# Griffin recurrent block with gated MLP, then a layer-normalised feed-forward block

A Trainium2 kernel in raw Bass, and a series of changes to it. Each change is traced through the code, then its result is given.

The kernel takes 4 × 1024 tokens in eight chunks of T = 512, and one period runs the feed-forward work of chunk `c` beside the convolution, gates and scan of chunk `after(c)`. Matrix products run on TensorE as three FP32R products of high and low parts. ScalarE does activations and rounds high parts, VectorE computes low remainders, taps, scan and sums, Pool normalises tokens and rounds units, and the sync queue moves `x`, weights and output. Order between engines comes from named semaphores that only rise, and `at` turns a chunk and a per-chunk count into the value to wait for. The `raw` weight buffer leaves its scope before `units_hi` and `units_lo` are allocated, so these reuse its bytes once the weights are split.

## The inputs

The reference program's inputs, by name, type and shape:

~~~text
L0_attn_x: float32 [4, 1024, 256]
L0_attn_norm1_w: float32 [256]
L0_attn_Wx: float32 [256, 256]
L0_attn_Wy: float32 [256, 256]
L0_attn_conv_w: float32 [4, 256]
L0_attn_conv_b: float32 [256]
L0_attn_Wi: float32 [256, 256]
L0_attn_Wa: float32 [256, 256]
L0_attn_lam: float32 [256]
L0_attn_Wo: float32 [256, 256]
L0_attn_norm2_w: float32 [256]
L0_attn_Wg: float32 [256, 1024]
L0_attn_Wu: float32 [256, 1024]
L0_attn_Wd: float32 [1024, 256]
L0_ffn_W1: float32 [256, 1024]
L0_ffn_b1: float32 [1024]
L0_ffn_W2: float32 [1024, 256]
L0_ffn_b2: float32 [256]
~~~

## The kernel

This version passes the check below.

~~~python
from contextlib import ExitStack
import concourse.bass as bass
from concourse import mybir
FP32 = mybir.dt.float32
FP32R = mybir.dt.float32r
ACT = mybir.ActivationFunctionType
ALU = mybir.AluOpType
P = 128
T = 512
TT = T // P
TAPS = 4
LOOKBACK = TAPS - 1
RMS_EPS = 1e-6
LN_EPS = 1e-5
C_CONST = 8.0
GATE_FLOOR = 1e-12
RING = 4
DMA = 16
def at(chunk, per_chunk, n):
    pair, k = chunk
    return pair * (2 * per_chunk) + (k * per_chunk + n)
def before(chunk):
    pair, k = chunk
    return pair, k - 1
def after(chunk):
    pair, k = chunk
    return pair, k + 1
def griffin_mlp_kernel(nc, x, norm1_w, Wx, Wy, conv_w, conv_b, Wi, Wa, lam, Wo, norm2_w, Wg, Wu, Wd,
                       W1, b1, W2, b2, out):
    B, S, D = x.shape
    H = Wg.shape[1]
    KD = D // P
    KH = H // P
    PAIRS = TT // 2
    CHUNKS = B * S // T
    assert S == 2 * T and KD == 2 and 2 * D == T and KH == 2 * RING
    x_dram = x.rearrange("b s d -> (b s) d").rearrange("(c t p) d -> c p t d", t=TT, p=P)
    out_dram = out.rearrange("b s d -> (b s) d").rearrange("(c t p) d -> c p t d", t=2, p=P)
    ctx = ExitStack()
    with ctx:
        def sb(name, shape, dt=FP32):
            return ctx.enter_context(nc.sbuf_tensor(name, shape, dt))
        def sem(name):
            return ctx.enter_context(nc.semaphore(name))
        dram = {"x": Wx, "y": Wy, "a": Wa, "i": Wi, "o": Wo, "g": Wg, "u": Wu, "d": Wd, "1": W1, "2": W2}
        w_hi, w_lo = {}, {}
        for n, w in dram.items():
            w_hi[n] = sb(f"w_{n}_hi", [P, w.shape[0] // P, w.shape[1]], FP32R)
            w_lo[n] = sb(f"w_{n}_lo", [P, w.shape[0] // P, w.shape[1]], FP32R)
        VECS = {"n1": 0, "cb": 2, "lam": 4, "n2": 6, "cw": 8, "b1": 16}
        NV = 16 + KH
        vec_rows = sb("vec_rows", [NV, P])
        vecs = sb("vecs", [P, NV])
        ident = sb("ident", [P, P])
        b2_rows = sb("b2_rows", [P, D])
        minus_half = sb("minus_half", [P, TT])
        half_c = sb("half_c", [P, KD])
        sp = sb("sp", [P, 5, KD])
        xs = [sb(f"xs{i}", [P, TT, D]) for i in range(2)]
        normed = sb("normed", [P, TT, D])
        h1 = sb("h1", [P, TT, D])
        row = sb("row", [P, TT, D])
        ss1 = sb("ss1", [P, TT])
        ss2 = sb("ss2", [P, TT])
        rstd1 = sb("rstd1", [P, TT])
        rstd2 = sb("rstd2", [P, TT])
        ln_stats = sb("ln_stats", [P, TT, 6])
        ln_mv = sb("ln_mv", [P, TT, 2])
        ln_rstd = sb("ln_rstd", [P, TT])
        tT_hi = sb("tT_hi", [P, KD, T], FP32R)
        tT_lo = sb("tT_lo", [P, KD, T], FP32R)
        mT_hi = sb("mT_hi", [P, KD, T], FP32R)
        mT_lo = sb("mT_lo", [P, KD, T], FP32R)
        uT_hi = sb("uT_hi", [P, KD, T], FP32R)
        uT_lo = sb("uT_lo", [P, KD, T], FP32R)
        xv = sb("xv", [P, KD, LOOKBACK + T])
        xb = sb("xb", [P, KD, T])
        decay = sb("decay", [P, KD, T])
        inp = sb("inp", [P, KD, T])
        gy = sb("gy", [P, KD, T])
        xtail = sb("xtail", [P, KD, LOOKBACK])
        h_last = sb("h_last", [P, KD])
        ring = sb("ring", [P, RING, T])
        psum = [ctx.enter_context(nc.psum_tensor(f"psum{i}", [P, T], FP32)) for i in range(8)]
        def vec(name, m):
            return vecs[:, VECS[name] + m:VECS[name] + m + 1]
        vecs_loaded = sem("vecs_loaded")
        b2_loaded = sem("b2_loaded")
        w_loaded = {n: sem(f"w_{n}_loaded") for n in dram}
        hi_split = {n: sem(f"w_{n}_hi_split") for n in dram}
        lo_split = {n: sem(f"w_{n}_lo_split") for n in dram}
        ident_zero = sem("ident_zero")
        ident_ready = sem("ident_ready")
        consts_ready = sem("consts_ready")
        vecs_transposed = sem("vecs_transposed")
        vecs_ready = sem("vecs_ready")
        lam_step = sem("lam_step")
        lam_abs = sem("lam_abs")
        lam_exp = sem("lam_exp")
        x_loaded = [sem(f"x_loaded{i}") for i in range(2)]
        out_stored = sem("out_stored")
        x_squared = sem("x_squared")
        rms1_ms = sem("rms1_ms")
        rms1_rstd = sem("rms1_rstd")
        t_ready = sem("t_ready")
        tT_done = sem("tT_done")
        tT_hi_ready = sem("tT_hi_ready")
        tT_lo_ready = sem("tT_lo_ready")
        wx_done = sem("wx_done")
        xhead_ready = sem("xhead_ready")
        xraw_ready = sem("xraw_ready")
        xtail_saved = sem("xtail_saved")
        tap_done = sem("tap_done")
        taps_added = sem("taps_added")
        xb_hi_ready = sem("xb_hi_ready")
        xb_lo_ready = sem("xb_lo_ready")
        wa_done = sem("wa_done")
        wi_done = sem("wi_done")
        wy_done = sem("wy_done")
        tanh_a_ready = sem("tanh_a_ready")
        tanh_i_ready = sem("tanh_i_ready")
        a_ready = sem("a_ready")
        a_squared = sem("a_squared")
        gate_room = sem("gate_room")
        gate_ready = sem("gate_ready")
        ix_ready = sem("ix_ready")
        b_ready = sem("b_ready")
        h_ready = sem("h_ready")
        h_saved = sem("h_saved")
        gy_ready = sem("gy_ready")
        hy_ready = sem("hy_ready")
        hy_hi_ready = sem("hy_hi_ready")
        hy_lo_ready = sem("hy_lo_ready")
        wo_done = sem("wo_done")
        h1_ready = sem("h1_ready")
        h1_squared = sem("h1_squared")
        rms2_ms = sem("rms2_ms")
        rms2_rstd = sem("rms2_rstd")
        u_ready = sem("u_ready")
        xh_ready = sem("xh_ready")
        uT_done = sem("uT_done")
        uT_hi_ready = sem("uT_hi_ready")
        uT_lo_ready = sem("uT_lo_ready")
        gate_done = sem("gate_done")
        up_done = sem("up_done")
        gelu_ready = sem("gelu_ready")
        gu_ready = sem("gu_ready")
        gu_hi_ready = sem("gu_hi_ready")
        gu_lo_ready = sem("gu_lo_ready")
        wd_done = sem("wd_done")
        s1_ready = sem("s1_ready")
        x1_ready = sem("x1_ready")
        x1T_done = sem("x1T_done")
        x1T_hi_ready = sem("x1T_hi_ready")
        x1T_lo_ready = sem("x1T_lo_ready")
        b2_added = sem("b2_added")
        w1_done = sem("w1_done")
        relu_ready = sem("relu_ready")
        hid_hi_ready = sem("hid_hi_ready")
        hid_lo_ready = sem("hid_lo_ready")
        w2_done = sem("w2_done")
        s2_ready = sem("s2_ready")
        out_ready = sem("out_ready")
        pool_carried = sem("pool_carried")
        dve_carried = sem("dve_carried")
        bn_done = [sem(f"bn{i}_done") for i in (1, 2)]
        mv_done = [sem(f"mv{i}_done") for i in (1, 2)]
        ve_done = [sem(f"ve{i}_done") for i in (1, 2)]
        ln_rstd_ready = [sem(f"ln{i}_rstd_ready") for i in (1, 2)]
        with nc.sbuf_tensor("raw_weights", [P, 4, KD * H], FP32) as raw:
            pass
        units_hi = sb("units_hi", [P, KH, T], FP32R)
        units_lo = sb("units_lo", [P, KH, T], FP32R)
        DD = KD * D
        raw_of = {
            "x": raw[:, 0, 0:DD], "y": raw[:, 0, DD:2 * DD], "a": raw[:, 0, 2 * DD:3 * DD],
            "i": raw[:, 0, 3 * DD:4 * DD], "o": row[:, 0:2, :].rearrange("p t d -> p (t d)"),
            "g": raw[:, 1, :], "u": raw[:, 2, :], "d": raw[:, 3, :], "1": raw[:, 0, :], "2": raw[:, 1, :],
        }
        def raw_w(n, k):
            width = dram[n].shape[1]
            return raw_of[n][:, k * width:(k + 1) * width]
        block = ctx.enter_context(nc.Block())
        @block.sync
        def _(sync):
            def load_x(chunk):
                pair, k = chunk
                sync.dma_start(xs[k % 2][:, :, :],
                               x_dram[bass.ds(pair * 2 + k, 1), :, :, :].rearrange("c p t d -> (c p) t d")
                               ).then_inc(x_loaded[k % 2], DMA)
            def load_w(n):
                kt = dram[n].shape[0] // P
                sync.dma_start(raw_of[n].rearrange("p (k n) -> p k n", k=kt),
                               dram[n].rearrange("(k p) n -> p k n", p=P)).then_inc(w_loaded[n], DMA)
            def store_out(chunk):
                pair, k = chunk
                for q in range(PAIRS):
                    sync.wait_ge(out_ready, at(chunk, 4, 2 * q + 2))
                    sync.dma_start(out_dram[bass.ds(pair * (2 * PAIRS) + (k * PAIRS + q), 1), :, :, :]
                                   .rearrange("c p t d -> (c p) t d"),
                                   row[:, 2 * q:2 * q + 2, :]).then_inc(out_stored, DMA)
            load_x((0, 0))
            for n in ("x", "y", "a", "i", "g", "u", "d", "o"):
                load_w(n)
            load_x((0, 1))
            for n in ("x", "y", "a", "i"):
                sync.wait_ge(hi_split[n], KD)
                sync.wait_ge(lo_split[n], KD)
            load_w("1")
            sync.wait_ge(hi_split["g"], KD)
            sync.wait_ge(lo_split["g"], KD)
            load_w("2")
            def period(chunk, more):
                if more:
                    sync.wait_ge(s1_ready, at(chunk, 2, 2))
                    load_x(after(after(chunk)))
                store_out(chunk)
            with sync.Fori(0, CHUNKS // 2 - 1) as pair:
                period((pair, 0), True)
                period((pair, 1), True)
            period((CHUNKS // 2 - 1, 0), False)
            period((CHUNKS // 2 - 1, 1), False)
            sync.wait_ge(out_stored, CHUNKS * PAIRS * DMA)
        @block.tensor
        def _(pe):
            def product(dst, n, m, hi, lo):
                for k in range(KD):
                    cols = slice(m * P, (m + 1) * P)
                    nc.tensor.matmul(dst, w_hi[n][:, k, cols], hi[:, k, :], start=(k == 0), stop=False)
                    nc.tensor.matmul(dst, w_hi[n][:, k, cols], lo[:, k, :], start=False, stop=False)
                    last = nc.tensor.matmul(dst, w_lo[n][:, k, cols], hi[:, k, :],
                                            start=False, stop=(k == KD - 1))
                return last
            def product_by_tokens(dst, n, tt, hi, lo):
                tiles = dram[n].shape[0] // P
                for k in range(tiles):
                    toks = slice(tt * P, (tt + 1) * P)
                    nc.tensor.matmul(dst, hi[:, k, toks], w_hi[n][:, k, :], start=(k == 0), stop=False)
                    nc.tensor.matmul(dst, hi[:, k, toks], w_lo[n][:, k, :], start=False, stop=False)
                    last = nc.tensor.matmul(dst, lo[:, k, toks], w_hi[n][:, k, :],
                                            start=False, stop=(k == tiles - 1))
                return last
            def transposed(src, done):
                for f in range(KD):
                    for tt in range(TT):
                        last = nc.tensor.transpose(psum[4 + f][:, tt * P:(tt + 1) * P],
                                                   src[:, tt, f * P:(f + 1) * P], ident[:, :])
                    last.then_inc(done, 1)
            def half_bank(bank, tt):
                return psum[bank + tt // 2][:, (tt % 2) * D:(tt % 2 + 1) * D]
            def transpose_t(c):
                pe.wait_ge(uT_lo_ready, at(before(c), 2, 2))
                pe.wait_ge(t_ready, at(c, 4, 4))
                transposed(normed, tT_done)
            def mix_x(c, banks_used=True):
                pe.wait_ge(tT_lo_ready, at(c, 2, 2))
                if banks_used:
                    pe.wait_ge(s2_ready, at(before(before(c)), 2, 2))
                for m in range(KD):
                    product(psum[6 + m][:, :], "x", m, tT_hi, tT_lo).then_inc(wx_done, 1)
            def mix_gates(c):
                pe.wait_ge(xb_lo_ready, at(c, 2, 2))
                for m in range(KD):
                    product(psum[6 + m][:, :], "a", m, mT_hi, mT_lo).then_inc(wa_done, 1)
                for m in range(KD):
                    product(psum[m][:, :], "i", m, mT_hi, mT_lo).then_inc(wi_done, 1)
            def mix_y(c):
                for m in range(KD):
                    pe.wait_ge(tanh_a_ready, at(c, 2, m + 1))
                    product(psum[6 + m][:, :], "y", m, tT_hi, tT_lo).then_inc(wy_done, 1)
            def mix_out(c):
                pe.wait_ge(hy_lo_ready, at(c, 2, 2))
                for tt in range(TT):
                    last = product_by_tokens(half_bank(4, tt), "o", tt, uT_hi, uT_lo)
                    if tt % 2:
                        last.then_inc(wo_done, 1)
            def transpose_u(c):
                pe.wait_ge(u_ready, at(c, 4, 4))
                transposed(normed, uT_done)
            def gate_up(c, m):
                if m == 0:
                    pe.wait_ge(uT_lo_ready, at(c, 2, 2))
                if m >= 2:
                    pe.wait_ge(gu_ready, at(c, 8, m - 1))
                bank = 2 * (m % 2)
                product(psum[bank][:, :], "g", m, uT_hi, uT_lo).then_inc(gate_done, 1)
                product(psum[bank + 1][:, :], "u", m, uT_hi, uT_lo).then_inc(up_done, 1)
            def down(c):
                pe.wait_ge(gu_lo_ready, at(c, 8, 8))
                for tt in range(TT):
                    last = product_by_tokens(half_bank(4, tt), "d", tt, units_hi, units_lo)
                    if tt % 2:
                        last.then_inc(wd_done, 1)
            def transpose_x1(c):
                pe.wait_ge(x1_ready, at(c, 4, 4))
                transposed(row, x1T_done)
            def mlp_up(c, mixing):
                for m in range(KH):
                    if m == 0:
                        pe.wait_ge(x1T_lo_ready, at(c, 2, 2))
                    if m == 2 and mixing:
                        pe.wait_ge(tanh_i_ready, at(after(c), 2, 2))
                    if m >= RING:
                        pe.wait_ge(relu_ready, at(c, 8, m - RING + 1))
                    product(psum[(m + 2) % RING][:, :], "1", m, mT_hi, mT_lo).then_inc(w1_done, 1)
            def mlp_down(c, tiles):
                if tiles[0] == 0:
                    pe.wait_ge(hid_lo_ready, at(c, 8, 8))
                    pe.wait_ge(s2_ready, at(before(c), 2, 2))
                for tt in tiles:
                    last = product_by_tokens(half_bank(6, tt), "2", tt, units_hi, units_lo)
                    if tt % 2:
                        last.then_inc(w2_done, 1)
            def period(c, mixing):
                for m in range(KH - 1):
                    gate_up(c, m)
                if mixing:
                    transpose_t(after(c))
                gate_up(c, KH - 1)
                if mixing:
                    mix_x(after(c))
                down(c)
                if mixing:
                    mix_gates(after(c))
                transpose_x1(c)
                if mixing:
                    mix_y(after(c))
                mlp_up(c, mixing)
                if mixing:
                    mix_out(after(c))
                mlp_down(c, range(TT - 1))
                if mixing:
                    transpose_u(after(c))
                mlp_down(c, range(TT - 1, TT))
            pe.wait_ge(ident_ready, 1)
            pe.wait_ge(vecs_loaded, 6 * DMA)
            nc.tensor.transpose(psum[0][:, 0:NV], vec_rows[:, :], ident[0:NV, 0:NV]).then_inc(vecs_transposed, 1)
            first = (0, 0)
            transpose_t(first)
            pe.wait_ge(lo_split["x"], KD)
            pe.wait_ge(hi_split["x"], KD)
            mix_x(first, banks_used=False)
            for n in ("a", "i", "y"):
                pe.wait_ge(lo_split[n], KD)
                pe.wait_ge(hi_split[n], KD)
            pe.wait_ge(vecs_ready, 1)
            mix_gates(first)
            mix_y(first)
            pe.wait_ge(lo_split["o"], KD)
            pe.wait_ge(hi_split["o"], KD)
            mix_out(first)
            transpose_u(first)
            for n in ("g", "u", "d", "1", "2"):
                pe.wait_ge(lo_split[n], dram[n].shape[0] // P)
                pe.wait_ge(hi_split[n], dram[n].shape[0] // P)
            with pe.Fori(0, CHUNKS // 2 - 1) as pair:
                period((pair, 0), True)
                period((pair, 1), True)
            period((CHUNKS // 2 - 1, 0), True)
            period((CHUNKS // 2 - 1, 1), False)
        @block.scalar
        def _(act):
            def square_x(c):
                pair, k = c
                act.wait_ge(x_loaded[k % 2], pair * DMA + (k // 2 + 1) * DMA)
                for tt in range(TT):
                    last = nc.scalar.activation(normed[:, tt, :], xs[k % 2][:, tt, :], ACT.Square,
                                                accum_out=ss1[:, tt:tt + 1])
                last.then_inc(x_squared, 1)
            def split_hi(dst, bank, done, ready, c):
                for f in range(KD):
                    act.wait_ge(done, at(c, 2, f + 1))
                    nc.scalar.activation(dst[:, f, :], psum[bank + f][:, :], ACT.Copy).then_inc(ready, 1)
            def conv_start(c):
                for m in range(KD):
                    act.wait_ge(wx_done, at(c, 2, m + 1))
                    if m == 0:
                        act.wait_ge(hy_ready, at(before(c), 2, 2))
                    nc.scalar.activation(xv[:, m, LOOKBACK:LOOKBACK + T], psum[6 + m][:, :],
                                         ACT.Copy).then_inc(xraw_ready, 1)
                    nc.scalar.activation(xb[:, m, :], psum[6 + m][:, :], ACT.Identity, bias=vec("cb", m),
                                         scale=vec("cw", LOOKBACK * KD + m)).then_inc(tap_done, 1)
            def xb_hi(c):
                for m in range(KD):
                    act.wait_ge(taps_added, at(c, 6, 4 + m + 1))
                    nc.scalar.activation(mT_hi[:, m, :], xb[:, m, :], ACT.Copy).then_inc(xb_hi_ready, 1)
            def decay_gate(c):
                for m in range(KD):
                    act.wait_ge(wa_done, at(c, 2, m + 1))
                    nc.scalar.activation(decay[:, m, :], psum[6 + m][:, :], ACT.Tanh,
                                         scale=0.5).then_inc(tanh_a_ready, 1)
                for m in range(KD):
                    act.wait_ge(tanh_a_ready, at(c, 2, m + 1))
                    nc.scalar.activation(decay[:, m, :], decay[:, m, :], ACT.Exp, bias=half_c[:, m:m + 1],
                                         scale=half_c[:, m:m + 1]).then_inc(a_ready, 1)
                act.wait_ge(xtail_saved, at(c, 1, 1))
                for m in range(KD):
                    act.wait_ge(a_ready, at(c, 2, m + 1))
                    nc.scalar.activation(xv[:, m, 0:T], decay[:, m, :], ACT.Square).then_inc(a_squared, 1)
            def input_gate(c):
                for m in range(KD):
                    act.wait_ge(wi_done, at(c, 2, m + 1))
                    nc.scalar.activation(inp[:, m, :], psum[m][:, :], ACT.Tanh,
                                         scale=0.5).then_inc(tanh_i_ready, 1)
            def gate_scale(c):
                for m in range(KD):
                    act.wait_ge(gate_room, at(c, 2, m + 1))
                    nc.scalar.activation(xv[:, m, 0:T], xv[:, m, 0:T], ACT.Sqrt,
                                         scale=-0.25).then_inc(gate_ready, 1)
            def gelu_y(c):
                for m in range(KD):
                    act.wait_ge(wy_done, at(c, 2, m + 1))
                    nc.scalar.activation(gy[:, m, :], psum[6 + m][:, :],
                                         ACT.Gelu_apprx_tanh).then_inc(gy_ready, 1)
            def square_h1(c):
                for tt in range(TT):
                    act.wait_ge(h1_ready, at(c, 2, tt // 2 + 1))
                    last = nc.scalar.activation(normed[:, tt, :], h1[:, tt, :], ACT.Square,
                                                accum_out=ss2[:, tt:tt + 1])
                last.then_inc(h1_squared, 1)
            def gelu_gate(c, m):
                act.wait_ge(gate_done, at(c, 8, m + 1))
                if m >= RING:
                    act.wait_ge(gu_lo_ready, at(c, 8, m - RING + 1))
                nc.scalar.activation(ring[:, m % RING, :], psum[2 * (m % 2)][:, :],
                                     ACT.Gelu_apprx_tanh).then_inc(gelu_ready, 1)
            def relu(c, m):
                act.wait_ge(w1_done, at(c, 8, m + 1))
                if m >= RING:
                    act.wait_ge(hid_lo_ready, at(c, 8, m - RING + 1))
                nc.scalar.activation(ring[:, m % RING, :], psum[(m + 2) % RING][:, :], ACT.Relu,
                                     bias=vec("b1", m)).then_inc(relu_ready, 1)
            def period(c, mixing):
                for m in range(KH - 1):
                    gelu_gate(c, m)
                    if m == 1 and mixing:
                        square_x(after(c))
                if mixing:
                    split_hi(tT_hi, 4, tT_done, tT_hi_ready, after(c))
                gelu_gate(c, KH - 1)
                if mixing:
                    conv_start(after(c))
                    xb_hi(after(c))
                    decay_gate(after(c))
                    input_gate(after(c))
                split_hi(mT_hi, 4, x1T_done, x1T_hi_ready, c)
                if mixing:
                    gate_scale(after(c))
                    gelu_y(after(c))
                for m in range(KH):
                    relu(c, m)
                if mixing:
                    square_h1(after(c))
                    split_hi(uT_hi, 4, uT_done, uT_hi_ready, after(c))
            for src, name, rows in ((norm1_w, "n1", KD), (conv_b, "cb", KD), (lam, "lam", KD),
                                    (norm2_w, "n2", KD), (b1, "b1", KH)):
                act.dma_start(vec_rows[VECS[name]:VECS[name] + rows, :],
                              src.rearrange("(k p) -> k p", p=P)).then_inc(vecs_loaded, DMA)
            act.dma_start(vec_rows[VECS["cw"]:VECS["cw"] + TAPS * KD, :],
                          conv_w.rearrange("t (k p) -> (t k) p", p=P)).then_inc(vecs_loaded, DMA)
            act.dma_start(b2_rows[:, :], b2.partition_broadcast(P)).then_inc(b2_loaded, DMA)
            first = (0, 0)
            square_x(first)
            act.wait_ge(vecs_ready, 1)
            nc.scalar.activation(sp[:, 0, :], vecs[:, VECS["lam"]:VECS["lam"] + KD], ACT.Abs).then_inc(lam_abs, 1)
            act.wait_ge(lam_abs, 1)
            nc.scalar.activation(sp[:, 1, :], sp[:, 0, :], ACT.Exp, scale=-1.0).then_inc(lam_exp, 1)
            split_hi(tT_hi, 4, tT_done, tT_hi_ready, first)
            for n in ("x", "y", "a", "i"):
                act.wait_ge(w_loaded[n], DMA)
                for k in range(KD):
                    if n in "xy":
                        act.wait_ge(vecs_ready, 1)
                        ins = nc.scalar.activation(w_hi[n][:, k, :], raw_w(n, k), ACT.Copy, scale=vec("n1", k))
                    else:
                        ins = nc.scalar.activation(w_hi[n][:, k, :], raw_w(n, k), ACT.Copy)
                    ins.then_inc(hi_split[n], 1)
            conv_start(first)
            xb_hi(first)
            act.wait_ge(consts_ready, 1)
            decay_gate(first)
            input_gate(first)
            gate_scale(first)
            gelu_y(first)
            square_h1(first)
            split_hi(uT_hi, 4, uT_done, uT_hi_ready, first)
            with act.Fori(0, CHUNKS // 2 - 1) as pair:
                period((pair, 0), True)
                period((pair, 1), True)
            period((CHUNKS // 2 - 1, 0), True)
            period((CHUNKS // 2 - 1, 1), False)
        @block.vector
        def _(dve):
            def split_lo(dst, hi, hi_ready, ready, c):
                for f in range(KD):
                    dve.wait_ge(hi_ready, at(c, 2, f + 1))
                    nc.vector.tensor_tensor(dst[:, f, :], psum[4 + f][:, :], hi[:, f, :].bitcast(FP32),
                                            ALU.subtract).then_inc(ready, 1)
            def convolve(c):
                dve.wait_ge(xhead_ready, at(c, 1, 1))
                for step, tap in enumerate(reversed(range(LOOKBACK))):
                    for m in range(KD):
                        if step == 0:
                            dve.wait_ge(xraw_ready, at(c, 2, m + 1))
                            dve.wait_ge(tap_done, at(c, 2, m + 1))
                        else:
                            dve.wait_ge(taps_added, at(c, 6, (step - 1) * KD + m + 1))
                        nc.vector.scalar_tensor_tensor(
                            xb[:, m, :], xv[:, m, tap:tap + T], vec("cw", tap * KD + m), xb[:, m, :],
                            ALU.mult, ALU.add).then_inc(taps_added, 1)
            def xb_lo(c):
                for m in range(KD):
                    dve.wait_ge(xb_hi_ready, at(c, 2, m + 1))
                    nc.vector.tensor_tensor(mT_lo[:, m, :], xb[:, m, :], mT_hi[:, m, :].bitcast(FP32),
                                            ALU.subtract).then_inc(xb_lo_ready, 1)
            def room(c):
                for m in range(KD):
                    dve.wait_ge(a_squared, at(c, 2, m + 1))
                    nc.vector.tensor_scalar(xv[:, m, 0:T], xv[:, m, 0:T], 1.0, -GATE_FLOOR, ALU.subtract,
                                            ALU.min).then_inc(gate_room, 1)
            def scan_input(c):
                for m in range(KD):
                    dve.wait_ge(tanh_i_ready, at(c, 2, m + 1))
                    nc.vector.scalar_tensor_tensor(inp[:, m, :], inp[:, m, :], 1.0, xb[:, m, :], ALU.add,
                                                   ALU.mult).then_inc(ix_ready, 1)
                for m in range(KD):
                    dve.wait_ge(gate_ready, at(c, 2, m + 1))
                    dve.wait_ge(ix_ready, at(c, 2, m + 1))
                    nc.vector.tensor_tensor(inp[:, m, :], inp[:, m, :], xv[:, m, 0:T],
                                            ALU.mult).then_inc(b_ready, 1)
            def scan(c, m):
                begins = c[1] % 2 == 0
                if not begins:
                    dve.wait_ge(h_saved, at(before(c), 2, 2))
                dve.wait_ge(b_ready, at(c, 2, m + 1))
                nc.vector.tensor_tensor_scan(xv[:, m, 0:T], decay[:, m, :], inp[:, m, :],
                                             0.0 if begins else h_last[:, m:m + 1],
                                             ALU.mult, ALU.add).then_inc(h_ready, 1)
            def gated(c):
                for m in range(KD):
                    dve.wait_ge(h_ready, at(c, 2, m + 1))
                    nc.vector.tensor_copy(h_last[:, m:m + 1], xv[:, m, T - 1:T]).then_inc(h_saved, 1)
                    dve.wait_ge(gy_ready, at(c, 2, m + 1))
                    nc.vector.tensor_tensor(gy[:, m, :], gy[:, m, :], xv[:, m, 0:T],
                                            ALU.mult).then_inc(hy_ready, 1)
            def hy_lo(c):
                for m in range(KD):
                    dve.wait_ge(hy_hi_ready, at(c, 2, m + 1))
                    nc.vector.tensor_tensor(uT_lo[:, m, :], gy[:, m, :], uT_hi[:, m, :].bitcast(FP32),
                                            ALU.subtract).then_inc(hy_lo_ready, 1)
            def add_mix(c):
                for q in range(PAIRS):
                    dve.wait_ge(wo_done, at(c, 2, q + 1))
                    nc.vector.tensor_tensor(h1[:, 2 * q:2 * q + 2, :].rearrange("p t d -> p (t d)"),
                                            psum[4 + q][:, :],
                                            xs[c[1] % 2][:, 2 * q:2 * q + 2, :].rearrange("p t d -> p (t d)"),
                                            ALU.add).then_inc(h1_ready, 1)
            def statistics(c, i, q, sum_ready):
                dve.wait_ge(sum_ready, at(c, 2, q + 1))
                for tt in (2 * q, 2 * q + 1):
                    nc.vector.bn_stats(ln_stats[:, tt, :], row[:, tt, :]).then_inc(bn_done[i], 1)
                for tt in (2 * q, 2 * q + 1):
                    dve.wait_ge(bn_done[i], at(c, 4, tt + 1))
                    dve.sem_inc(dve_carried, 1)
                    last = nc.vector.bn_aggr(ln_mv[:, tt, :], ln_stats[:, tt, :])
                last.then_inc(mv_done[i], 1)
            def normalise(c, i, q, ready):
                dve.wait_ge(ln_rstd_ready[i], at(c, 2, q + 1))
                for tt in (2 * q, 2 * q + 1):
                    nc.vector.tensor_scalar(row[:, tt, :], row[:, tt, :], ln_mv[:, tt, 0:1],
                                            ln_rstd[:, tt:tt + 1], ALU.subtract, ALU.mult).then_inc(ready, 1)
            def first_sum(c, q):
                dve.wait_ge(wd_done, at(c, 2, q + 1))
                if q == 0:
                    dve.wait_ge(xh_ready, at(c, 2, 2))
                    dve.wait_ge(out_stored, at(before(c), 2 * DMA, 2 * DMA))
                nc.vector.tensor_tensor(row[:, 2 * q:2 * q + 2, :].rearrange("p t d -> p (t d)"),
                                        psum[4 + q][:, :],
                                        xs[c[1] % 2][:, 2 * q:2 * q + 2, :].rearrange("p t d -> p (t d)"),
                                        ALU.add).then_inc(s1_ready, 1)
            def second_sum(c, q):
                dve.wait_ge(w2_done, at(c, 2, q + 1))
                dve.wait_ge(b2_added, at(c, 4, 2 * q + 2))
                flat = row[:, 2 * q:2 * q + 2, :].rearrange("p t d -> p (t d)")
                nc.vector.tensor_tensor(flat, psum[6 + q][:, :], flat, ALU.add).then_inc(s2_ready, 1)
            def gate_times_up(c, m):
                dve.wait_ge(gelu_ready, at(c, 8, m + 1))
                dve.wait_ge(up_done, at(c, 8, m + 1))
                nc.vector.tensor_tensor(ring[:, m % RING, :], psum[2 * (m % 2) + 1][:, :],
                                        ring[:, m % RING, :], ALU.mult).then_inc(gu_ready, 1)
            def unit_lo(c, m, hi_ready, ready):
                dve.wait_ge(hi_ready, at(c, 8, m + 1))
                nc.vector.tensor_tensor(units_lo[:, m, :], ring[:, m % RING, :],
                                        units_hi[:, m, :].bitcast(FP32), ALU.subtract).then_inc(ready, 1)
            def period(c, mixing):
                n = after(c)
                for m in range(KH):
                    gate_times_up(c, m)
                    if m:
                        unit_lo(c, m - 1, gu_hi_ready, gu_lo_ready)
                    if m == KH - 2 and mixing:
                        split_lo(tT_lo, tT_hi, tT_hi_ready, tT_lo_ready, n)
                unit_lo(c, KH - 1, gu_hi_ready, gu_lo_ready)
                if mixing:
                    convolve(n)
                first_sum(c, 0)
                statistics(c, 0, 0, s1_ready)
                if mixing:
                    xb_lo(n)
                normalise(c, 0, 0, x1_ready)
                first_sum(c, 1)
                statistics(c, 0, 1, s1_ready)
                normalise(c, 0, 1, x1_ready)
                if mixing:
                    room(n)
                split_lo(mT_lo, mT_hi, x1T_hi_ready, x1T_lo_ready, c)
                if mixing:
                    scan_input(n)
                    scan(n, 0)
                unit_lo(c, 0, hid_hi_ready, hid_lo_ready)
                if mixing:
                    scan(n, 1)
                unit_lo(c, 1, hid_hi_ready, hid_lo_ready)
                if mixing:
                    gated(n)
                unit_lo(c, 2, hid_hi_ready, hid_lo_ready)
                unit_lo(c, 3, hid_hi_ready, hid_lo_ready)
                if mixing:
                    hy_lo(n)
                for m in range(4, KH):
                    unit_lo(c, m, hid_hi_ready, hid_lo_ready)
                if mixing:
                    add_mix(n)
                second_sum(c, 0)
                statistics(c, 1, 0, s2_ready)
                normalise(c, 1, 0, out_ready)
                if mixing:
                    split_lo(uT_lo, uT_hi, uT_hi_ready, uT_lo_ready, n)
                second_sum(c, 1)
                statistics(c, 1, 1, s2_ready)
                normalise(c, 1, 1, out_ready)
            def weight_lo(n, norm=None):
                for k in range(dram[n].shape[0] // P):
                    dve.wait_ge(hi_split[n], k + 1)
                    hi = w_hi[n][:, k, :].bitcast(FP32)
                    if norm:
                        ins = nc.vector.scalar_tensor_tensor(w_lo[n][:, k, :], raw_w(n, k), vec(norm, k), hi,
                                                             ALU.mult, ALU.subtract)
                    else:
                        ins = nc.vector.tensor_tensor(w_lo[n][:, k, :], raw_w(n, k), hi, ALU.subtract)
                    ins.then_inc(lo_split[n], 1)
            steps = 0
            def lam_stepped(ins):
                nonlocal steps
                steps += 1
                ins.then_inc(lam_step, 1)
                dve.wait_ge(lam_step, steps)
            dve.wait_ge(vecs_transposed, 1)
            nc.vector.tensor_copy(vecs[:, :], psum[0][:, 0:NV]).then_inc(vecs_ready, 1)
            dve.wait_ge(vecs_ready, 1)
            lams = vecs[:, VECS["lam"]:VECS["lam"] + KD]
            e, z, s, poly = (sp[:, i, :] for i in (1, 2, 3, 4))
            dve.wait_ge(lam_exp, 1)
            lam_stepped(nc.vector.tensor_scalar(z, e, 2.0, None, ALU.add))
            lam_stepped(nc.vector.reciprocal(s, z))
            lam_stepped(nc.vector.tensor_tensor(s, s, e, ALU.mult))
            lam_stepped(nc.vector.tensor_tensor(z, s, s, ALU.mult))
            lam_stepped(nc.vector.tensor_scalar(poly, z, 1.0 / 17.0, None, ALU.mult))
            for odd in range(15, 1, -2):
                lam_stepped(nc.vector.scalar_tensor_tensor(poly, poly, 1.0 / odd, z, ALU.add, ALU.mult))
            lam_stepped(nc.vector.scalar_tensor_tensor(poly, poly, 1.0, s, ALU.add, ALU.mult))
            lam_stepped(nc.vector.tensor_scalar(z, lams, 0.0, -0.5 * C_CONST, ALU.max, ALU.mult))
            nc.vector.scalar_tensor_tensor(half_c[:, :], poly, -C_CONST, z, ALU.mult,
                                           ALU.add).then_inc(consts_ready, 1)
            first = (0, 0)
            split_lo(tT_lo, tT_hi, tT_hi_ready, tT_lo_ready, first)
            for n in ("x", "y"):
                weight_lo(n, "n1")
            for n in ("a", "i"):
                weight_lo(n)
            convolve(first)
            xb_lo(first)
            for n in ("g", "u"):
                weight_lo(n, "n2")
            room(first)
            scan_input(first)
            for m in range(KD):
                scan(first, m)
            gated(first)
            hy_lo(first)
            weight_lo("o")
            weight_lo("d")
            add_mix(first)
            weight_lo("1")
            split_lo(uT_lo, uT_hi, uT_hi_ready, uT_lo_ready, first)
            weight_lo("2")
            with dve.Fori(0, CHUNKS // 2 - 1) as pair:
                period((pair, 0), True)
                period((pair, 1), True)
            period((CHUNKS // 2 - 1, 0), True)
            period((CHUNKS // 2 - 1, 1), False)
        @block.gpsimd
        def _(pool):
            def carry():
                pool.sem_inc(pool_carried, 1)
            def rms(c, ss, squared, ms_done, rstd, rstd_ready):
                pool.wait_ge(squared, at(c, 1, 1))
                carry()
                nc.gpsimd.tensor_scalar(rstd[:, :], ss[:, :], 1.0 / D, RMS_EPS, ALU.mult,
                                        ALU.add).then_inc(ms_done, 1)
                pool.wait_ge(ms_done, at(c, 1, 1))
                nc.gpsimd.tensor_tensor(rstd[:, :], rstd[:, :], minus_half[:, :], ALU.pow).then_inc(rstd_ready, 1)
            def norm_t(c):
                rms(c, ss1, x_squared, rms1_ms, rstd1, rms1_rstd)
                pool.wait_ge(uT_done, at(before(c), 2, 2))
                pool.wait_ge(rms1_rstd, at(c, 1, 1))
                carry()
                for tt in range(TT):
                    nc.gpsimd.tensor_scalar(normed[:, tt, :], xs[c[1] % 2][:, tt, :], rstd1[:, tt:tt + 1], 0.0,
                                            ALU.mult, ALU.add).then_inc(t_ready, 1)
            def head(c):
                pool.wait_ge(hy_ready, at(before(c), 2, 2))
                carry()
                if c[1] % 2 == 0:
                    nc.gpsimd.memset(xv[:, :, 0:LOOKBACK], 0.0).then_inc(xhead_ready, 1)
                else:
                    pool.wait_ge(xtail_saved, at(before(c), 1, 1))
                    carry()
                    nc.gpsimd.tensor_copy(xv[:, :, 0:LOOKBACK], xtail[:, :, :]).then_inc(xhead_ready, 1)
            def tail(c):
                pool.wait_ge(xhead_ready, at(c, 1, 1))
                pool.wait_ge(xraw_ready, at(c, 2, 2))
                carry()
                nc.gpsimd.tensor_copy(xtail[:, :, :], xv[:, :, T:T + LOOKBACK]).then_inc(xtail_saved, 1)
            def hy_hi(c, m):
                pool.wait_ge(hy_ready, at(c, 2, m + 1))
                carry()
                nc.gpsimd.tensor_scalar(uT_hi[:, m, :], gy[:, m, :], 1.0, 0.0, ALU.mult,
                                        ALU.add).then_inc(hy_hi_ready, 1)
            def norm_u(c):
                rms(c, ss2, h1_squared, rms2_ms, rstd2, rms2_rstd)
                pool.wait_ge(rms2_rstd, at(c, 1, 1))
                carry()
                for tt in range(TT):
                    nc.gpsimd.tensor_scalar(normed[:, tt, :], h1[:, tt, :], rstd2[:, tt:tt + 1], 0.0,
                                            ALU.mult, ALU.add).then_inc(u_ready, 1)
            def add_x_h1(c):
                for q in range(PAIRS):
                    x_pair = xs[c[1] % 2][:, 2 * q:2 * q + 2, :]
                    nc.gpsimd.tensor_tensor(x_pair, x_pair, h1[:, 2 * q:2 * q + 2, :],
                                            ALU.add).then_inc(xh_ready, 1)
            def ln_scale(c, i, q):
                pool.wait_ge(mv_done[i], at(c, 2, q + 1))
                pair_rstd = ln_rstd[:, 2 * q:2 * q + 2]
                carry()
                nc.gpsimd.tensor_scalar(pair_rstd, ln_mv[:, 2 * q:2 * q + 2, 1], 1.0, LN_EPS, ALU.mult,
                                        ALU.add).then_inc(ve_done[i], 1)
                pool.wait_ge(ve_done[i], at(c, 2, q + 1))
                nc.gpsimd.tensor_tensor(pair_rstd, pair_rstd, minus_half[:, 0:2],
                                        ALU.pow).then_inc(ln_rstd_ready[i], 1)
            def add_b2(c):
                for tt in range(TT):
                    pool.wait_ge(x1T_done, at(c, 2, 2))
                    nc.gpsimd.tensor_tensor(row[:, tt, :], row[:, tt, :], b2_rows[:, :],
                                            ALU.add).then_inc(b2_added, 1)
            def unit_hi(c, m, unit_ready, ready):
                pool.wait_ge(unit_ready, at(c, 8, m + 1))
                carry()
                nc.gpsimd.tensor_scalar(units_hi[:, m, :], ring[:, m % RING, :], 1.0, 0.0, ALU.mult,
                                        ALU.add).then_inc(ready, 1)
            def period(c, mixing):
                n = after(c)
                for m in range(KH):
                    unit_hi(c, m, gu_ready, gu_hi_ready)
                    if m == 2 and mixing:
                        norm_t(n)
                        head(n)
                if mixing:
                    tail(n)
                ln_scale(c, 0, 0)
                ln_scale(c, 0, 1)
                add_b2(c)
                unit_hi(c, 0, relu_ready, hid_hi_ready)
                unit_hi(c, 1, relu_ready, hid_hi_ready)
                unit_hi(c, 2, relu_ready, hid_hi_ready)
                if mixing:
                    hy_hi(n, 0)
                unit_hi(c, 3, relu_ready, hid_hi_ready)
                if mixing:
                    hy_hi(n, 1)
                for m in range(4, KH):
                    unit_hi(c, m, relu_ready, hid_hi_ready)
                if mixing:
                    norm_u(n)
                ln_scale(c, 1, 0)
                if mixing:
                    add_x_h1(n)
                ln_scale(c, 1, 1)
            def weight_hi(n, norm=None):
                width = dram[n].shape[1]
                pool.wait_ge(w_loaded[n], DMA)
                for k in range(dram[n].shape[0] // P):
                    nc.gpsimd.tensor_scalar(w_hi[n][:, k, :], raw_w(n, k), vec(norm, k) if norm else 1.0, 0.0,
                                            ALU.mult, ALU.add).then_inc(hi_split[n], 1)
            nc.gpsimd.memset(ident[:, :], 0.0).then_inc(ident_zero, 1)
            nc.gpsimd.memset(minus_half[:, :], -0.5)
            pool.wait_ge(ident_zero, 1)
            nc.gpsimd.affine_select(out=ident[:, :], in_=ident[:, :], compare_op=ALU.not_equal, fill=1.0,
                                    base=0, pattern=[[-1, P]], channel_multiplier=1).then_inc(ident_ready, 1)
            first = (0, 0)
            norm_t(first)
            head(first)
            tail(first)
            pool.wait_ge(vecs_ready, 1)
            for n in ("g", "u"):
                weight_hi(n, "n2")
            weight_hi("o")
            for m in range(KD):
                hy_hi(first, m)
            weight_hi("d")
            norm_u(first)
            add_x_h1(first)
            weight_hi("1")
            weight_hi("2")
            pool.wait_ge(b2_loaded, DMA)
            for n in ("g", "u", "d", "1", "2"):
                pool.wait_ge(lo_split[n], dram[n].shape[0] // P)
            with pool.Fori(0, CHUNKS // 2 - 1) as pair:
                period((pair, 0), True)
                period((pair, 1), True)
            period((CHUNKS // 2 - 1, 0), True)
            period((CHUNKS // 2 - 1, 1), False)
_INS = ["L0_attn_x", "L0_attn_norm1_w", "L0_attn_Wx", "L0_attn_Wy", "L0_attn_conv_w", "L0_attn_conv_b",
        "L0_attn_Wi", "L0_attn_Wa", "L0_attn_lam", "L0_attn_Wo", "L0_attn_norm2_w", "L0_attn_Wg",
        "L0_attn_Wu", "L0_attn_Wd", "L0_ffn_W1", "L0_ffn_b1", "L0_ffn_W2", "L0_ffn_b2"]
_OUTS = [((4, 1024, 256), "float32")]
def kernel(**inputs):
    import numpy as _np
    import concourse.bacc as _bacc
    from concourse import mybir as _mybir
    from concourse.bass_utils import run_bass_kernel_spmd as _run
    nc = _bacc.Bacc("TRN2", target_bir_lowering=False, num_devices=1)
    arrays, args = {}, []
    for name in _INS:
        a = _np.ascontiguousarray(inputs[name])
        arrays[f"in_{name}_dram"] = a
        args.append(nc.dram_tensor(f"in_{name}_dram", a.shape, _mybir.dt.from_np(a.dtype), kind="ExternalInput").ap())
    for i, (shape, dtype) in enumerate(_OUTS):
        dt = _mybir.dt.from_np(_np.dtype(dtype))
        args.append(nc.dram_tensor(f"out_{i}_dram", shape, dt, kind="ExternalOutput").ap())
    griffin_mlp_kernel(nc, *args)
    r = _run(nc, [arrays], core_ids=[0])
    got = tuple(r.results[0][f"out_{i}_dram"] for i in range(len(_OUTS)))
    return got[0]
~~~

## The check

Each version is built for the chip and then run in the instruction-level simulator with its race detector on. The run must end, and the outputs must be finite and agree with the reference within bounds. A version can fail by a data race (a PSUM bank conflict among them), a semaphore race, a deadlock, NaN or inf, wrong values, a read of memory that it has not written, or a refusal by the build. The simulator fills memory that was never written with NaN and refuses most reads of bytes that still belong to an earlier tile.

## Change 1, to the kernel above

~~~diff
--- before.py
+++ after.py
@@ -702,7 +702,7 @@
         @block.gpsimd
         def _(pool):
             def carry():
-                pool.sem_inc(pool_carried, 1)
+                pool.wait_ge(ident_ready, 1)
             def rms(c, ss, squared, ms_done, rstd, rstd_ready):
                 pool.wait_ge(squared, at(c, 1, 1))
                 carry()
~~~

The change makes `carry` on the Pool queue wait for `ident_ready` to reach 1 where it used to increment `pool_carried`. Two things are to be checked: whether `ident_ready` is certain to reach 1 without needing anything behind the first `carry`, and whether each Pool instruction after `carry` is still held by the wait that precedes the call.

The Pool queue begins with `nc.gpsimd.memset(ident[:, :], 0.0).then_inc(ident_zero, 1)`, which waits for nothing. After `pool.wait_ge(ident_zero, 1)` comes the `affine_select` that ends in `.then_inc(ident_ready, 1)`. The first `carry` is met in `rms`, called from `norm_t(first)`, which stands below these lines. So `ident_ready` reaches 1 from work ahead of every `carry`, and no circle can form. A wait compares and does not lower the value, so it is still 1 in each trip of `pool.Fori` and in the two closing periods.

In `unit_hi` the order is `pool.wait_ge(unit_ready, at(c, 8, m + 1))`, then the wait in `carry`, then the `tensor_scalar`. Both waits stand ahead of it on one in-order queue, so it starts only when both have passed. `norm_t` already stacks waits this way, on `uT_done` and on `rms1_rstd`. In the odd branch of `head`, the waits on `hy_ready` and `xtail_saved` both precede the `tensor_copy`. The replaced increment raised `pool_carried`, which feeds no wait.

Verdict: it passes the check.

Result: the version passed the check.

## Change 2, on top of change 1

~~~diff
--- before.py
+++ after.py
@@ -60,6 +60,7 @@
         normed = sb("normed", [P, TT, D])
         h1 = sb("h1", [P, TT, D])
         row = sb("row", [P, TT, D])
+        unused = sb("unused", [P, D])
         ss1 = sb("ss1", [P, TT])
         ss2 = sb("ss2", [P, TT])
         rstd1 = sb("rstd1", [P, TT])
@@ -161,8 +162,6 @@
         w2_done = sem("w2_done")
         s2_ready = sem("s2_ready")
         out_ready = sem("out_ready")
-        pool_carried = sem("pool_carried")
-        dve_carried = sem("dve_carried")
         bn_done = [sem(f"bn{i}_done") for i in (1, 2)]
         mv_done = [sem(f"mv{i}_done") for i in (1, 2)]
         ve_done = [sem(f"ve{i}_done") for i in (1, 2)]
@@ -364,7 +363,7 @@
                 pair, k = c
                 act.wait_ge(x_loaded[k % 2], pair * DMA + (k // 2 + 1) * DMA)
                 for tt in range(TT):
-                    last = nc.scalar.activation(normed[:, tt, :], xs[k % 2][:, tt, :], ACT.Square,
+                    last = nc.scalar.activation(unused[:, :], xs[k % 2][:, tt, :], ACT.Square,
                                                 accum_out=ss1[:, tt:tt + 1])
                 last.then_inc(x_squared, 1)
             def split_hi(dst, bank, done, ready, c):
@@ -415,7 +414,7 @@
             def square_h1(c):
                 for tt in range(TT):
                     act.wait_ge(h1_ready, at(c, 2, tt // 2 + 1))
-                    last = nc.scalar.activation(normed[:, tt, :], h1[:, tt, :], ACT.Square,
+                    last = nc.scalar.activation(unused[:, :], h1[:, tt, :], ACT.Square,
                                                 accum_out=ss2[:, tt:tt + 1])
                 last.then_inc(h1_squared, 1)
             def gelu_gate(c, m):
@@ -491,6 +490,8 @@
             period((CHUNKS // 2 - 1, 1), False)
         @block.vector
         def _(dve):
+            waits = dve.alloc_register("dve_waits")
+            dve.reg_mov(waits, 0)
             def split_lo(dst, hi, hi_ready, ready, c):
                 for f in range(KD):
                     dve.wait_ge(hi_ready, at(c, 2, f + 1))
@@ -561,7 +562,7 @@
                     nc.vector.bn_stats(ln_stats[:, tt, :], row[:, tt, :]).then_inc(bn_done[i], 1)
                 for tt in (2 * q, 2 * q + 1):
                     dve.wait_ge(bn_done[i], at(c, 4, tt + 1))
-                    dve.sem_inc(dve_carried, 1)
+                    dve.reg_add(waits, waits, 1)
                     last = nc.vector.bn_aggr(ln_mv[:, tt, :], ln_stats[:, tt, :])
                 last.then_inc(mv_done[i], 1)
             def normalise(c, i, q, ready):
@@ -701,8 +702,10 @@
             period((CHUNKS // 2 - 1, 1), False)
         @block.gpsimd
         def _(pool):
+            waits = pool.alloc_register("pool_waits")
+            pool.reg_mov(waits, 0)
             def carry():
-                pool.wait_ge(ident_ready, 1)
+                pool.reg_add(waits, waits, 1)
             def rms(c, ss, squared, ms_done, rstd, rstd_ready):
                 pool.wait_ge(squared, at(c, 1, 1))
                 carry()
~~~

The change sends the `ACT.Square` outputs of `square_x` and `square_h1` to a new buffer `unused`, and puts additions to a register `waits` in place of the wait in `carry` and the increment of `dve_carried`. Two things are to be checked: whether successive writes to `unused` are ordered without a wait, and whether instructions after each `reg_add` stay behind the wait before it.

The loop in `square_x` makes TT = 4 trips, and each issues `nc.scalar.activation(unused[:, :], xs[k % 2][:, tt, :], ACT.Square,` over the same 256 columns of all 128 partitions. In the version it starts from, each trip wrote its own slice `normed[:, tt, :]`. The only wait, on `x_loaded[k % 2]`, stands above the loop, and only the last activation carries `x_squared`. The Trainium skill's page "ScalarE: Activation LUTs" says that back-to-back ACTIVATEs overlap. So in `square_x(first)` the trip `tt = 1` writes `unused` while nothing shows that `tt = 0` has finished: a data race. `square_h1` repeats the fault later, since its `h1_ready` waits count VectorE work.

Each `reg_add` stands between a wait and its instruction on the same in-order queue, so that place holds.

On a chip the overlap would harm nothing, because `unused` serves only as an output and the sums go to `ss1` and `ss2`. The race detector's rule is broken all the same.

Verdict: it fails with a data race.

Result: the version failed with a data race.

~~~text
RaceCondition: Single-core race (core 0)
WRITE(unused) without proper synchronization with prior op WRITE(unused) which is Activation instruction #8, but this WRITE is only synchronized with Activation instructions through #0.
Prior Instruction I-2075 : ACT Activation wait:S[x_loaded0]>=16 out=[dt.float32@unused_set:[[256, 128], [1, 256]], dt.float32@ss1_set:[[4, 128], [1, 1]]] in=[dt.float32@xs0_set:[[1024, 128], [1, 256]], 0, 1, 0] func=ActivationFunctionType.Square 
Current Instruction I-2076 : ACT Activation out=[dt.float32@unused_set:[[256, 128], [1, 256]], dt.float32@ss1_set+1:[[4, 128], [1, 1]]] in=[dt.float32@xs0_set+256:[[1024, 128], [1, 256]], 0, 1, 0] func=ActivationFunctionType.Square 
~~~

## Change 3, to the kernel above

~~~diff
--- before.py
+++ after.py
@@ -199,10 +199,18 @@
                     sync.dma_start(out_dram[bass.ds(pair * (2 * PAIRS) + (k * PAIRS + q), 1), :, :, :]
                                    .rearrange("c p t d -> (c p) t d"),
                                    row[:, 2 * q:2 * q + 2, :]).then_inc(out_stored, DMA)
+            sync.sem_inc(out_stored, DMA)
             load_x((0, 0))
-            for n in ("x", "y", "a", "i", "g", "u", "d", "o"):
+            for src, name, rows in ((norm1_w, "n1", KD), (conv_b, "cb", KD), (lam, "lam", KD),
+                                    (norm2_w, "n2", KD), (b1, "b1", KH)):
+                sync.dma_start(vec_rows[VECS[name]:VECS[name] + rows, :],
+                              src.rearrange("(k p) -> k p", p=P)).then_inc(vecs_loaded, DMA)
+            sync.dma_start(vec_rows[VECS["cw"]:VECS["cw"] + TAPS * KD, :],
+                          conv_w.rearrange("t (k p) -> (t k) p", p=P)).then_inc(vecs_loaded, DMA)
+            for n in ("x", "y", "a", "i", "g", "u", "o", "d"):
                 load_w(n)
             load_x((0, 1))
+            sync.dma_start(b2_rows[:, :], b2.partition_broadcast(P)).then_inc(b2_loaded, DMA)
             for n in ("x", "y", "a", "i"):
                 sync.wait_ge(hi_split[n], KD)
                 sync.wait_ge(lo_split[n], KD)
@@ -220,7 +228,7 @@
                 period((pair, 1), True)
             period((CHUNKS // 2 - 1, 0), False)
             period((CHUNKS // 2 - 1, 1), False)
-            sync.wait_ge(out_stored, CHUNKS * PAIRS * DMA)
+            sync.wait_ge(out_stored, DMA + CHUNKS * PAIRS * DMA)
         @block.tensor
         def _(pe):
             def product(dst, n, m, hi, lo):
@@ -252,10 +260,8 @@
                 pe.wait_ge(uT_lo_ready, at(before(c), 2, 2))
                 pe.wait_ge(t_ready, at(c, 4, 4))
                 transposed(normed, tT_done)
-            def mix_x(c, banks_used=True):
+            def mix_x(c):
                 pe.wait_ge(tT_lo_ready, at(c, 2, 2))
-                if banks_used:
-                    pe.wait_ge(s2_ready, at(before(before(c)), 2, 2))
                 for m in range(KD):
                     product(psum[6 + m][:, :], "x", m, tT_hi, tT_lo).then_inc(wx_done, 1)
             def mix_gates(c):
@@ -306,7 +312,6 @@
             def mlp_down(c, tiles):
                 if tiles[0] == 0:
                     pe.wait_ge(hid_lo_ready, at(c, 8, 8))
-                    pe.wait_ge(s2_ready, at(before(c), 2, 2))
                 for tt in tiles:
                     last = product_by_tokens(half_bank(6, tt), "2", tt, units_hi, units_lo)
                     if tt % 2:
@@ -339,13 +344,16 @@
             transpose_t(first)
             pe.wait_ge(lo_split["x"], KD)
             pe.wait_ge(hi_split["x"], KD)
-            mix_x(first, banks_used=False)
-            for n in ("a", "i", "y"):
+            mix_x(first)
+            pe.wait_ge(lo_split["y"], KD)
+            pe.wait_ge(hi_split["y"], KD)
+            for m in range(KD):
+                product(psum[2 + m][:, :], "y", m, tT_hi, tT_lo).then_inc(wy_done, 1)
+            for n in ("a", "i"):
                 pe.wait_ge(lo_split[n], KD)
                 pe.wait_ge(hi_split[n], KD)
             pe.wait_ge(vecs_ready, 1)
             mix_gates(first)
-            mix_y(first)
             pe.wait_ge(lo_split["o"], KD)
             pe.wait_ge(hi_split["o"], KD)
             mix_out(first)
@@ -393,6 +401,7 @@
                     act.wait_ge(tanh_a_ready, at(c, 2, m + 1))
                     nc.scalar.activation(decay[:, m, :], decay[:, m, :], ACT.Exp, bias=half_c[:, m:m + 1],
                                          scale=half_c[:, m:m + 1]).then_inc(a_ready, 1)
+            def square_decay(c):
                 act.wait_ge(xtail_saved, at(c, 1, 1))
                 for m in range(KD):
                     act.wait_ge(a_ready, at(c, 2, m + 1))
@@ -407,10 +416,10 @@
                     act.wait_ge(gate_room, at(c, 2, m + 1))
                     nc.scalar.activation(xv[:, m, 0:T], xv[:, m, 0:T], ACT.Sqrt,
                                          scale=-0.25).then_inc(gate_ready, 1)
-            def gelu_y(c):
+            def gelu_y(c, bank=6):
                 for m in range(KD):
                     act.wait_ge(wy_done, at(c, 2, m + 1))
-                    nc.scalar.activation(gy[:, m, :], psum[6 + m][:, :],
+                    nc.scalar.activation(gy[:, m, :], psum[bank + m][:, :],
                                          ACT.Gelu_apprx_tanh).then_inc(gy_ready, 1)
             def square_h1(c):
                 for tt in range(TT):
@@ -476,12 +485,14 @@
                         ins = nc.scalar.activation(w_hi[n][:, k, :], raw_w(n, k), ACT.Copy)
                     ins.then_inc(hi_split[n], 1)
             conv_start(first)
+            gelu_y(first, bank=2)
             xb_hi(first)
             act.wait_ge(consts_ready, 1)
             decay_gate(first)
+            square_decay(first)
             input_gate(first)
             gate_scale(first)
-            gelu_y(first)
+            act.preload_act_table(ACT.Gelu_apprx_tanh)
             square_h1(first)
             split_hi(uT_hi, 4, uT_done, uT_hi_ready, first)
             with act.Fori(0, CHUNKS // 2 - 1) as pair:
@@ -682,18 +693,18 @@
             xb_lo(first)
             for n in ("g", "u"):
                 weight_lo(n, "n2")
+            weight_lo("o")
             room(first)
+            weight_lo("d")
             scan_input(first)
             for m in range(KD):
                 scan(first, m)
             gated(first)
             hy_lo(first)
-            weight_lo("o")
-            weight_lo("d")
+            weight_lo("1")
             add_mix(first)
-            weight_lo("1")
+            weight_lo("2")
             split_lo(uT_lo, uT_hi, uT_hi_ready, uT_lo_ready, first)
-            weight_lo("2")
             with dve.Fori(0, CHUNKS // 2 - 1) as pair:
                 period((pair, 0), True)
                 period((pair, 1), True)
~~~

The change adds vector and `b2` loads on sync, increments `out_stored` at the start, splits `square_decay` from `decay_gate`, drops two `s2_ready` waits, and reorders first-chunk work. Two things are to be checked: whether `a_squared` and `out_stored` count what `room` and `first_sum` wait for in every chunk, and whether all writes to `vec_rows` and `b2_rows` have landed when `vecs_loaded` and `b2_loaded` release their readers.

`square_decay(first)` raises `a_squared` to 2, which serves `room(first)`. ACT's `period` still calls only `decay_gate(after(c))`, which now ends at `a_ready`, so `room` of the second chunk needs 3 against 2. `out_stored` starts 16 up, yet `first_sum` of the second chunk still waits for 32, reached with one of two stores done. In the prologue, `weight_lo("d")` now precedes `scan_input(first)`, while Pool's `weight_hi("d")` stands behind `hy_hi`, which needs that scan. All three faults come after the vector loads.

SP now issues six DMAs into `vec_rows`, and ACT's six `act.dma_start` transfers into the same rows remain. Ahead of SP's first stand only `sync.sem_inc(out_stored, DMA)` and `load_x((0, 0))`. The Trainium skill's page "DMA: Bandwidth & Descriptors" leaves only a waited completion semaphore to order DMAs, so two queues write the `n1` rows unordered: a data race. PE's wait of 96 can also pass on five groups landed twice, 160, without the taps. `b2_loaded` is doubled likewise.

Verdict: it fails with a data race.

Result: the version failed with a data race.

~~~text
RaceCondition: Single-core race (core 0)
WRITE(vec_rows) without proper synchronization with prior op WRITE(vec_rows) that updates vecs_loaded to 16, but this WRITE only waited on vecs_loaded >= 0. Both are SDMA packets (numbered per (queue, engine) ring, over the whole run, in the order their producers registered them): prior is packets on HWDGE queue of Activation (qActDynamicHW) engines 0,1 (#0 on engine 0); current is packets on HWDGE queue of SP (qSPDynamicHW) engines 0,1 (#1 on engine 0): different DMA queues, and nothing but a waited semaphore orders packets across queues. Remedy: wait the earlier DMA's semaphore before issuin [cut]
[cut]
~~~
